# A change to a kernel

A Trainium2 kernel in Tile for eight cores. Each change is traced through the code before it is run; then its result is given, and at the end why.

## The inputs

From the reference program:

~~~python
kernel_name = 'mk_xattn_seq_d2_seqx_r8_cdd753'
_drawn_inputs = setup_float32
~~~

## The kernel

This version passes the check below.

~~~python
from concourse import mybir
import concourse.bass as bass
from concourse.masks import make_identity
AF = mybir.ActivationFunctionType
ALU = mybir.AluOpType
AX = mybir.AxisListType
BF = mybir.dt.bfloat16
FH = mybir.dt.float16
F32 = mybir.dt.float32
ET = mybir.EngineType
def input_shard_spec():
    c = ("core_a", "core_b", "hbm")
    return {"x": (c, None, None), "ctx_2048": (c, None, None)}
def kernel(tc, ins, outs):
    with tc.sbuf_pool(name="sb", bufs=1) as sb, tc.psum_pool(name="ps", bufs=1) as ps:
        with tc.manual_schedule(engines={ET.PE, ET.Activation, ET.DVE, ET.Pool, ET.SP}):
            _body(tc, ins, outs, sb, ps)
def _body(tc, ins, outs, sb, ps):
    nc = tc.nc
    ins = {k: v[tuple(slice(None) for _ in v.shape)] for k, v in ins.items()}
    P0 = "L0_xattn_"
    P1 = "L1_xattn_"
    V, A, G, PE, SP = nc.vector, nc.scalar, nc.gpsimd, nc.tensor, nc.sync
    def T(shape, dt, name):
        return sb.tile(shape, dt, name=name)
    def bank(i, name, shape=None, dt=F32):
        shape = shape or (128, 512)
        return ps.tile(list(shape), dt, name=name, tag=f"b{i}")
    def mm(o, l, r, start=False, stop=False):
        PE.matmul(o, l, r, start=start, stop=stop, skip_group_check=True)
    def mms(lst, start=True, stop=True):
        n = len(lst)
        for i, (o, l, r) in enumerate(lst):
            mm(o, l, r, start and i == 0, stop and i == n - 1)
    def v2(ap):
        return ap.rearrange("p (a t) -> p a t", a=2)
    xin = ins["x"][0]
    ctx = ins["ctx_2048"][0]
    def load_vec(eng, name, src, n, dt=BF):
        t = T([128, n], dt, name)
        with nc.allow_non_contiguous_dma(reason="small vector"):
            eng.dma_start(out=t[:], in_=src.rearrange("(a p) -> p a", p=128))
        return t
    def load_T(name, src):
        r, c = src.shape
        t = T([128, c // 128, r], BF, name)
        SP.dma_start_transpose(t[:], src)
        return t
    dmy = T([128, 512], BF, "dmy")
    V.memset(dmy[:], 0.0)
    def fill(t, n, cols=512):
        for _ in range(n):
            mm(t[:, 0:cols], dmy[:, 0:128], dmy[:, 0:cols], True, True)
    A.preload_act_table(AF.Abs_reciprocal_sqrt)
    idf = T([128, 128], F32, "idf")
    make_identity(nc, idf[:])
    x = T([128, 256], BF, "x")
    SP.dma_start(out=x[:], in_=xin)
    mw1 = T([128, 2, 160], BF, "mw1")
    A.dma_start(out=mw1[:], in_=ins[P0 + "maa_w1"].rearrange("(a p) c -> p a c", p=128))
    ln1w = load_vec(SP, "ln1w", ins[P0 + "ln1_w"], 2)
    ln1b = load_vec(A, "ln1b", ins[P0 + "ln1_b"], 2)
    mxf = load_vec(G, "mxf", ins[P0 + "maa_x"], 2, F32)
    prev = T([128, 2, 2], BF, "prev")
    with nc.allow_non_contiguous_dma(reason="small vector"):
        G.dma_start(out=prev[:], in_=ctx[0:2].rearrange("r (a p) -> p r a", p=128))
    w2f = T([128, 256], BF, "w2f")
    G.dma_start(out=w2f[:], in_=ins[P0 + "maa_w2"][0:4].flatten_outer_dims())
    eps = T([128, 1], F32, "eps")
    V.memset(eps[:], 1e-5)
    xB = T([128, 128], FH, "xB")
    V.memset(xB[:], 0.0)
    V.memset(xB[32:33, :], 1.0)
    hsel = T([128, 16], BF, "hsel")
    with nc.allow_low_precision(reason="exact 0/1"):
        V.tensor_reduce(hsel[:], idf[:].rearrange("p (h d) -> p h d", d=8), AX.X, ALU.add)
    blk = T([128, 128], BF, "blk")
    V.tensor_copy(blk[:].rearrange("p (h d) -> p h d", d=8), hsel[:, :, None].to_broadcast([128, 16, 8]))
    idb = T([128, 128], BF, "idb")
    V.tensor_copy(idb[:], idf[:])
    Cm = T([128, 128], BF, "Cm")
    ob = T([128, 128], BF, "ob")
    idh = T([128, 128], FH, "idh")
    V.tensor_copy(idh[:], idf[:])
    w2B = T([128, 5, 256], BF, "w2B")
    V.memset(w2B[:], 0.0)
    msk = T([128, 4], F32, "msk")
    V.tensor_reduce(msk[:], idf[:].rearrange("p (f c) -> p f c", f=4), AX.X, ALU.add)
    R = T([128, 1032], BF, "R")
    A.activation(R[:, 0:1024].rearrange("p (d m) -> p d m", d=8), blk[:, None, :].to_broadcast([128, 8, 128]), AF.Copy, scale=-0.125)
    sel = T([128, 8, 128], BF, "sel")
    A.activation(sel[:].rearrange("p d (h k) -> p d h k", k=8),
                 idb[:].rearrange("p (h d) -> p d h", d=8)[:, :, :, None].to_broadcast([128, 8, 16, 8]), AF.Copy)
    dw1 = T([128, 2, 128], BF, "dw1")
    dw2 = T([128, 256], BF, "dw2")
    Cx = T([128, 2, 257], BF, "Cx")
    V.memset(ob[:], 0.0078125)
    wext = [T([128, 4, 128], F32, f"wext{i}") for i in range(2)]
    for i in range(2):
        V.memset(wext[i][:, :, 0:1], 0.0)
    WvT = load_T("WvT", ins[P0 + "Wv"])
    WkT = load_T("WkT", ins[P0 + "Wk"])
    WrT = load_T("WrT", ins[P0 + "Wr"])
    WgT = load_T("WgT", ins[P0 + "Wg"])
    G.dma_start(out=w2B[0:32, 4, :], in_=ins[P0 + "maa_w2"][4])
    G.dma_start(out=w2B[32:33, :, :], in_=ins[P0 + "maa_stack"].rearrange("(o f) e -> o f e", o=1))
    with nc.allow_non_contiguous_dma(reason="small rows"):
        G.dma_start(out=dw1[:, :, 0:64], in_=ins[P0 + "decay_w1"].rearrange("(a p) c -> p a c", p=128))
    G.dma_start(out=dw2[0:64, :], in_=ins[P0 + "decay_w2"])
    tdec = load_vec(G, "tdec", ins[P0 + "time_decay"], 2)
    s0 = T([128, 2, 8], BF, "s0")
    with nc.allow_non_contiguous_dma(reason="state"):
        G.dma_start(out=s0[:], in_=ctx[2:10, :].flatten().rearrange("(T p d) -> p T d", p=128, d=8))
    uvec = load_vec(G, "uvec", ins[P0 + "faaaa"].flatten(), 2, F32)
    W1o = T([128, 1024], BF, "W1o")
    G.dma_start(out=W1o[:], in_=ins[P1 + "Wo"])
    ln2w = load_vec(G, "ln2w", ins[P0 + "ln2_w"], 2)
    ln2b = load_vec(G, "ln2b", ins[P0 + "ln2_b"], 2)
    gnw = load_vec(G, "gnw", ins[P0 + "gn_w"], 2, F32)
    gnb = load_vec(G, "gnb", ins[P0 + "gn_b"], 2, F32)
    u = T([128, 256], BF, "u")
    G.dma_start(out=u[:], in_=ctx)
    fmk = load_vec(G, "fmk", ins[P0 + "ffn_maa_k"], 2)
    def load_n(name, src):
        t = T([128, 2, 256], BF, name)
        SP.dma_start(out=t[:], in_=src.rearrange("(c p) e -> p c e", p=128))
        return t
    Won = load_n("Won", ins[P0 + "Wo"])
    Frn = load_n("Frn", ins[P0 + "ffn_Wr"])
    Fvn = load_n("Fvn", ins[P0 + "ffn_Wv"])
    FkT = load_T("FkT", ins[P0 + "ffn_Wk"])
    Wi = [load_T(f"Wi{c}", ins[P1 + f"Winj{c}"]) for c in range(2)]
    Wq = [load_T("Wq0", ins[P1 + "Wqkv0"]), T([128, 1, 3072], BF, "Wq1")]
    for lo, hi in ((0, 2048), (2048, 3072)):
        SP.dma_start_transpose(Wq[1][:, :, lo:hi], ins[P1 + "Wqkv1"][lo:hi])
    pt = bank(0, "pt")
    fill(pt, 8)
    st = T([128, 6], F32, "st")
    mv = T([128, 2], F32, "mv")
    rs = T([128, 1], F32, "rs")
    V.tensor_scalar(R[:].rearrange("p (d r) -> p d r", r=129)[:, :, 0:128].rearrange("p d (h e) -> p d h e", e=8)[:, :, :, 0],
                    hsel[:, None, :].to_broadcast([128, 8, 16]), 0.875, None, ALU.mult)
    V.bn_stats(st[:], x[:])
    V.bn_aggr(mv[:], st[:])
    A.activation(rs[:], mv[:, 1:2], AF.Abs_reciprocal_sqrt, bias=eps[:])
    bc = T([128, 128], BF, "bc")
    V.scalar_tensor_tensor(bc[:], blk[:], -0.125, idb[:], ALU.mult, ALU.add)
    xh = T([128, 256], FH, "xh")
    V.tensor_scalar(xh[:], x[:], mv[:, 0:1], rs[:], ALU.subtract, ALU.mult)
    V.memset(dw1[:, :, 64:128], 0.0)
    V.memset(dw2[64:128, :], 0.0)
    xe = T([128, 2, 130], FH, "xe")
    V.tensor_copy(xe[:, :, 1], prev[:, 1, :])
    mB = T([128, 2, 160], FH, "mB")
    A.preload_act_table(AF.Exp)
    for e in range(2):
        A.activation(mB[:, e, :], mw1[:, e, :], AF.Copy, scale=mxf[:, e:e + 1])
    nm = T([128, 1], F32, "nm")
    A.activation(nm[:], mv[:, 0:1], AF.Copy, scale=-1.0)
    xc = T([128, 256], FH, "xc")
    A.activation(xc[:], x[:], AF.Identity, bias=nm[:])
    mms([(pt[:, e * 128:(e + 1) * 128], xh[:, e * 128:(e + 1) * 128], idh[:]) for e in range(2)])
    for e in range(2):
        V.tensor_scalar(xe[:, e, 2:130], pt[:, e * 128:(e + 1) * 128], ln1w[:, e:e + 1], ln1b[:, e:e + 1], ALU.mult, ALU.add)
    cur = [xe[:, e, 2:130] for e in range(2)]
    sx = T([128, 2, 128], FH, "sx")
    V.tensor_tensor(sx[:], xe[:, :, 1:129], xe[:, :, 2:130], ALU.subtract)
    pl = bank(1, "pl")
    fill(pl, 3, 256)
    ln = [(pl[0:(128, 32)[o], o * 128:(o + 1) * 128], w_[:, e, o * 128:min(160, o * 128 + 128)], s_[e])
          for w_, s_ in ((mw1, cur), (mB, [sx[:, 0, :], sx[:, 1, :]])) for o in range(2) for e in range(2)]
    mms(ln)
    xA = T([128, 128], FH, "xA")
    A.activation(xA[:], pl[:, 0:128], AF.Tanh)
    A.activation(xB[0:32, :], pl[0:32, 128:256], AF.Tanh)
    w2A = T([128, 4, 256], BF, "w2A")
    for f in (1, 2, 0, 3):
        V.tensor_scalar(w2A[:, f, :], w2f[:], msk[:, f:f + 1], None, ALU.mult)
    V.tensor_scalar(Cm[:], idf[:], -0.0078125, None, ALU.add)
    V.memset(Cx[:].rearrange("p a b -> p (a b)")[:, 128:385], -0.001953125)
    V.memset(Cx[:, :, 256:257], 0.001953125)
    for c in range(2):
        V.tensor_scalar(Cx[:, c, c * 128:(c + 1) * 128], idf[:], 0.5, -0.001953125, ALU.mult, ALU.add)
    pw = bank(0, "pw")
    mms([(pw[:, 0:128], dw1[:, e, :], cur[e]) for e in range(2)], stop=False)
    def feat(pf, WT, src, start, stop):
        mms([(pf[:, o * 128:(o + 1) * 128], WT[:, e, o * 128:(o + 1) * 128], src[e]) for o in range(2) for e in range(2)], start, stop)
    xm = {}
    def pm_mm(f, b):
        pm = bank(b, f"pm{f}")
        l = []
        for e in range(2):
            o = pm[:, e * 128:(e + 1) * 128]
            if f < 4:
                l.append((o, w2A[:, f, e * 128:(e + 1) * 128], xA[:]))
            l.append((o, w2B[:, f, e * 128:(e + 1) * 128], xB[:]))
        mms(l)
        return pm
    def xm_tt(f, pm):
        t = T([128, 2, 128], FH, f"xm{f}")
        V.tensor_tensor(t[:], v2(pm[:, 0:256]), sx[:], ALU.mult)
        xm[f] = [t[:, e, :] for e in range(2)]
    pvT = bank(5, "pvT")
    feat(pvT, WvT, cur, True, False)
    pm1 = pm_mm(1, 2)
    pm2 = pm_mm(2, 3)
    pm0 = pm_mm(0, 4)
    pkT = bank(6, "pkT")
    feat(pkT, WkT, cur, True, False)
    xm_tt(1, pm1)
    xm_tt(2, pm2)
    xm_tt(0, pm0)
    mms([(pw[:, 0:128], dw1[:, e, :], xm[1][e]) for e in range(2)], start=False)
    dwT = T([128, 128], FH, "dwT")
    A.activation(dwT[:], pw[:, 0:128], AF.Tanh)
    pm3 = pm_mm(3, 2)
    xm_tt(3, pm3)
    ae = [T([128, 8, 128], BF, f"ae{i}") for i in range(2)]
    for i in range(2):
        V.tensor_copy(ae[i][:, :, 0], s0[:, i, :])
    feat(pvT, WvT, xm[2], False, True)
    vT = T([128, 2, 128], FH, "vT")
    A.copy(vT[:], v2(pvT[:, 0:256]))
    blkU = T([128, 2, 128], BF, "blkU")
    for i in range(2):
        A.activation(blkU[:, i, :], blk[:], AF.Copy, scale=uvec[:, i:i + 1])
    pm4 = pm_mm(4, 4)
    xm_tt(4, pm4)
    feat(pkT, WkT, xm[0], False, True)
    kT = T([128, 2, 128], FH, "kT")
    V.tensor_copy(kT[:], v2(pkT[:, 0:256]))
    pw2 = bank(1, "pw2")
    mms([(pw2[:, i * 128:(i + 1) * 128], dw2[:, i * 128:(i + 1) * 128], dwT[:]) for i in range(2)])
    e1 = T([128, 2, 128], F32, "e1")
    A.activation(e1[:, 0, :], pw2[:, 0:128], AF.Exp, bias=tdec[:, 0:1])
    def vexp(c, b):
        Ti, dh = c // 2, c % 2
        pv = bank(b, f"pv{c}")
        mms([(pv[:, d * 128:(d + 1) * 128], sel[:, dh * 4 + d, :], vT[:, Ti, :]) for d in range(4)])
        return pv
    pv0 = vexp(0, 0)
    A.activation(wext[0][:, :, 1:128], e1[:, 0:1, 0:127].to_broadcast([128, 4, 127]), AF.Exp, scale=-1.0)
    pv1 = vexp(1, 3)
    prT = bank(7, "prT")
    feat(prT, WrT, cur, True, False)
    feat(prT, WrT, xm[3], False, True)
    V.tensor_tensor(ae[0][:, 0:4, 1:128], pv0[:].rearrange("p (d t) -> p d t", d=4)[:, :, 0:127],
                    kT[:, 0:1, 0:127].to_broadcast([128, 4, 127]), ALU.mult)
    ve = {}
    def ve_copy(c, pv):
        ve[c] = T([128, 4, 128], BF, f"ve{c}")
        A.copy(ve[c][:], pv[:].rearrange("p (d t) -> p d t", d=4))
    def ae_tt(eng, c):
        Ti, dh = c // 2, c % 2
        eng.tensor_tensor(ae[Ti][:, dh * 4:dh * 4 + 4, 1:128], ve[c][:, :, 0:127],
                          kT[:, Ti:Ti + 1, 0:127].to_broadcast([128, 4, 127]), ALU.mult)
    ve_copy(1, pv1)
    pv2 = vexp(2, 5)
    pv3 = vexp(3, 0)
    rT = T([128, 2, 128], BF, "rT")
    A.copy(rT[:], v2(prT[:, 0:256]))
    ve_copy(2, pv2)
    A.activation(e1[:, 1, :], pw2[:, 128:256], AF.Exp, bias=tdec[:, 1:2])
    A.activation(wext[1][:, :, 1:128], e1[:, 1:2, 0:127].to_broadcast([128, 4, 127]), AF.Exp, scale=-1.0)
    S = {}
    pr = {}
    def scan(c):
        Ti, dh = c // 2, c % 2
        S[c] = T([128, 4, 128], BF, f"S{c}")
        V.tensor_tensor_scan(S[c][:].rearrange("p a b -> p (a b)"), wext[Ti][:].rearrange("p a b -> p (a b)"),
                             ae[Ti][:, dh * 4:dh * 4 + 4, :].rearrange("p a b -> p (a b)"), 0.0, ALU.mult, ALU.add)
    def prod(c):
        pr[c] = T([128, 4, 128], BF, f"pr{c}")
        V.tensor_tensor(pr[c][:], S[c][:], rT[:, c // 2:c // 2 + 1, :].to_broadcast([128, 4, 128]), ALU.mult)
    patt = [bank(6 + i, f"patt{i}") for i in range(2)]
    def red(c):
        Ti, dh = c // 2, c % 2
        for d in range(4):
            o = (dh * 4 + d) * 128
            mm(patt[Ti][:, 0:128], R[:, o:o + 128], pr[c][:, d, :], start=(dh == 0 and d == 0), stop=(c == 3 and d == 3))
    ae_tt(G, 1)
    ae_tt(G, 2)
    scan(0)
    prod(0)
    pg = bank(2, "pg")
    feat(pg, WgT, cur, True, False)
    feat(pg, WgT, xm[4], False, True)
    ve_copy(3, pv3)
    rk = T([128, 2, 128], BF, "rk")
    G.tensor_tensor(rk[:], rT[:], kT[:], ALU.mult)
    ae_tt(G, 3)
    th = T([128, 256], F32, "th")
    A.activation(th[:], pg[:, 0:256], AF.Tanh, scale=0.5)
    A.preload_act_table(AF.Abs_reciprocal_sqrt)
    scan(1)
    scan(2)
    prod(1)
    prod(2)
    pn = [bank((1, 5)[i], f"pn{i}") for i in range(2)]
    pwo = [bank((0, 3)[e], f"pwo{e}") for e in range(2)]
    pFr = bank(4, "pFr")
    for e in range(2):
        mms([(pwo[e][:, 0:257], Won[:, c, e * 128:(e + 1) * 128], Cx[:, c, :]) for c in range(2)])
    def wT(pt_, Wn):
        mms([(pt_[:, (e * 2 + c) * 128:(e * 2 + c + 1) * 128], Wn[:, c, e * 128:(e + 1) * 128], idb[:]) for c in range(2) for e in range(2)])
    red(0)
    wT(pFr, Frn)
    pc = bank(5, "pc")
    mms([(pc[:, i * 128:(i + 1) * 128], blkU[:, i, :], rk[:, i, :]) for i in range(2)])
    cx = T([128, 2, 128], FH, "cx")
    A.copy(cx[:], v2(pc[:, 0:256]))
    cv = T([128, 2, 128], BF, "cv")
    G.tensor_tensor(cv[:], cx[:], vT[:], ALU.mult)
    fmr = load_vec(G, "fmr", ins[P0 + "ffn_maa_r"], 2)
    fk1 = T([128, 2, 256], BF, "fk1")
    G.tensor_tensor(fk1[:], FkT[:], fmk[:, :, None].to_broadcast([128, 2, 256]), ALU.mult)
    rwf = load_vec(G, "rwf", ins[P1 + "r_w_bias"].flatten(), 8, F32)
    bof = load_vec(G, "bof", ins[P1 + "bo"], 1, F32)
    xe2 = T([128, 2, 130], FH, "xe2")
    G.tensor_tensor(xe2[:, :, 1], prev[:, 0, :], ln2b[:], ALU.subtract)
    FrT = T([128, 2, 256], BF, "FrT")
    A.copy(FrT[:].rearrange("p a b -> p (a b)"), pFr[:])
    fr1 = T([128, 2, 256], BF, "fr1")
    G.tensor_tensor(fr1[:], FrT[:], fmr[:, :, None].to_broadcast([128, 2, 256]), ALU.mult)
    fill(pn[0], 2)
    red(1)
    red(2)
    fill(pn[0], 2)
    mm(patt[0][:, 0:128], bc[:], cv[:, 0, :], stop=True)
    mm(patt[1][:, 0:128], bc[:], cv[:, 1, :])
    WoW = [T([128, 2, 257], FH, f"WoW{i}") for i in range(2)]
    def wow(i, e):
        A.activation(WoW[i][:, e, :], pwo[e][:, 0:257], AF.Copy, scale=(gnw, gnb)[i][:, e:e + 1])
    sq = T([128, 2, 128], BF, "sq")
    rg = T([128, 2, 128], F32, "rg")
    pgn = T([128, 2, 128], F32, "pgn")
    agT = T([128, 2, 128], FH, "agT")
    g2T = T([128, 2, 128], FH, "g2T")
    def gn_var(i):
        A.activation(sq[:, i, :], patt[i][:, 0:128], AF.Square)
        mm(pn[i][:, 0:128], blk[:], sq[:, i, :], True, True)
        A.activation(rg[:, i, :], pn[i][:, 0:128], AF.Abs_reciprocal_sqrt, bias=eps[:], scale=0.125)
    def out_proj(i, e, t, stop=False):
        for o in range(2):
            mm(pxc[:, o * 128:(o + 1) * 128], WoW[i][:, e, o * 128:(o + 1) * 128], t)
        mm(px1[:, 0:256], t, WoW[i][:, e, 0:256])
        mm(px1[:, 0:256], t, WoW[i][:, e, 256:257].to_broadcast([128, 256]), stop=stop)
    def gn_out(i):
        V.tensor_tensor(agT[:, i, :], pgn[:, i, :], rg[:, i, :], ALU.mult)
        out_proj(0, i, agT[:, i, :], i == 1)
    scan(3)
    prod(3)
    wow(1, 0)
    wow(1, 1)
    gn_var(0)
    wow(0, 0)
    wow(0, 1)
    fill(pn[1], 1)
    red(3)
    px1 = bank(1, "px1")
    pxc = bank(4, "pxc")
    mms([(pxc[:, o * 128:(o + 1) * 128], xc[:, o * 128:(o + 1) * 128], idh[:]) for o in range(2)], stop=False)
    V.scalar_tensor_tensor(g2T[:].rearrange("p a b -> p (a b)"), th[:], 1.0, pg[:, 0:256], ALU.add, ALU.mult)
    V.tensor_tensor(pgn[:, 0, :], patt[0][:, 0:128], g2T[:, 0, :], ALU.mult)
    gn_var(1)
    mm(px1[:, 0:256], idb[:], x[:], start=True)
    WoC = T([128, 8, 128], FH, "WoC")
    pwc = [bank(6 + i, f"pwc{i}") for i in range(2)]
    def woc(i):
        for n in range(4):
            o = (i * 4 + n) * 128
            mm(pwc[i][:, n * 128:(n + 1) * 128], W1o[:, o:o + 128], Cm[:], n == 0, n == 3)
    for e in range(2):
        out_proj(1, e, g2T[:, e, :])
    gn_out(0)
    V.tensor_tensor(pgn[:, 1, :], patt[1][:, 0:128], g2T[:, 1, :], ALU.mult)
    woc(0)
    pFv = bank(0, "pFv")
    wT(pFv, Fvn)
    FvT = T([128, 2, 256], BF, "FvT")
    A.copy(FvT[:].rearrange("p a b -> p (a b)"), pFv[:])
    gn_out(1)
    V.tensor_copy(WoC[:, 0:4, :], pwc[0][:].rearrange("p (n o) -> p n o", n=4))
    woc(1)
    V.tensor_copy(WoC[:, 4:8, :], pwc[1][:].rearrange("p (n o) -> p n o", n=4))
    mxs = []
    for p in range(2):
        m = T([128, 2, 128], BF, f"mx{p}")
        G.memset(m[:], 0.0)
        mxs.append(m)
    v1 = T([128, 2, 16, 65], FH, "v1")
    G.memset(v1[:, :, :, 64:65], 1.0)
    hot = T([128, 128], BF, "hot")
    G.memset(hot[:], 0.0)
    G.memset(hot[0:1, :], 1.0)
    G.memset(hot[64:65, :], 1.0)
    def uc(c):
        return u[:, c * 128:(c + 1) * 128]
    pj = {}
    def qk_u(p, b=6):
        pj[p] = bank(b, f"pq{p}")
        l = []
        for w in range(2):
            o0 = w * 1024 + p * 128
            l += [(pj[p][:, w * 256 + c * 128:w * 256 + (c + 1) * 128], Wi[c][:, 0, o0:o0 + 128], uc(c)) for c in range(2)]
        mms(l, stop=False)
    sqx = T([128, 2, 128], BF, "sqx")
    rs2 = T([128, 128], F32, "rs2")
    A.activation(sqx[:], v2(pxc[:, 0:256]), AF.Square)
    pk = bank(3, "pk")
    prr = bank(5, "prr")
    mms([(pk[:, o * 128:(o + 1) * 128], FkT[:, e, o * 128:(o + 1) * 128], ln2b[:, e:e + 1].to_broadcast([128, 128])) for e in range(2) for o in range(2)], stop=False)
    mms([(prr[:, 0:256], ln2b[:, e:e + 1].to_broadcast([128, 128]), FrT[:, e, :]) for e in range(2)], stop=False)
    pvar = bank(2, "pvar")
    fill(pvar, 1)
    mms([(pvar[:, 0:128], ob[:], sqx[:, e, :]) for e in range(2)])
    A.activation(rs2[:], pvar[:, 0:128], AF.Abs_reciprocal_sqrt, bias=eps[:], scale=0.5)
    A.preload_act_table(AF.Exp)
    for e in range(2):
        V.scalar_tensor_tensor(xe2[:, e, 2:130], pxc[:, e * 128:(e + 1) * 128], ln2w[:, e:e + 1], rs2[:], ALU.mult, ALU.mult)
    cur2 = [xe2[:, e, 2:130] for e in range(2)]
    sx2 = T([128, 2, 128], FH, "sx2")
    V.tensor_tensor(sx2[:], xe2[:, :, 1:129], xe2[:, :, 2:130], ALU.subtract)
    fill(pvar, 2)
    mms([(pk[:, o * 128:(o + 1) * 128], FkT[:, e, o * 128:(o + 1) * 128], cur2[e]) for e in range(2) for o in range(2)], False, False)
    mms([(prr[:, 0:256], cur2[e], FrT[:, e, :]) for e in range(2)], False, False)
    mms([(pk[:, o * 128:(o + 1) * 128], fk1[:, e, o * 128:(o + 1) * 128], sx2[:, e, :]) for e in range(2) for o in range(2)], False, True)
    mms([(prr[:, 0:256], sx2[:, e, :], fr1[:, e, :]) for e in range(2)], False, True)
    kk = T([128, 2, 128], FH, "kk")
    r1 = T([128, 2, 128], FH, "r1")
    V.tensor_scalar(r1[:], v2(pk[:, 0:256]), 0.0, None, ALU.max)
    V.tensor_tensor(kk[:], r1[:], r1[:], ALU.mult)
    thr = T([128, 256], F32, "thr")
    A.activation(thr[:], prr[:, 0:256], AF.Tanh, scale=0.5)
    pq0 = [bank(6, "pq0"), bank(7, "pk0")]
    for w in range(2):
        mms([(pq0[w][:, c * 128:(c + 1) * 128], Wi[c][:, 0, w * 1024:w * 1024 + 128], uc(c)) for c in range(2)], stop=False)
    qk_u(1, 2)
    pkv = bank(4, "pkv")
    mms([(pkv[:, 0:256], kk[:, e, :], FvT[:, e, :]) for e in range(2)])
    pvv = {}
    def v_u(hf, c, b):
        pvv[hf, c] = bank(b, f"pvv{hf}{c}")
        o0 = 2048 + hf * 512
        mm(pvv[hf, c][:], uc(c), Wi[c][:, 0, o0:o0 + 512], start=True)
    v_u(0, 0, 3)
    v_u(0, 1, 5)
    tmp = T([128, 256], F32, "tmp")
    V.scalar_tensor_tensor(tmp[:], thr[:], 1.0, pkv[:, 0:256], ALU.add, ALU.mult)
    z = T([128, 256], FH, "z")
    V.scalar_tensor_tensor(z[:], tmp[:], 0.5, px1[:, 0:256], ALU.mult, ALU.add)
    zb = T([128, 256], FH, "zb")
    G.tensor_scalar(zb[:], z[:], bof[:], None, ALU.add)
    every = T([128, 8, 256], BF, "every")
    mine = T([128, 256], BF, "mine")
    def zc(c):
        return z[:, c * 128:(c + 1) * 128]
    qT, kT1 = {}, {}
    attn = T([128, 8, 2, 128], FH, "attn")
    attT = T([128, 8, 256], FH, "attT")
    def qk_z(p):
        l = []
        for w in range(2):
            o0 = w * 1024 + p * 128
            l += [(pj[p][:, w * 256 + c * 128:w * 256 + (c + 1) * 128], Wq[c][:, 0, o0:o0 + 128], zc(c)) for c in range(2)]
        mms(l, start=False)
    def q_evac(p):
        qT[p] = T([128, 256], FH, f"q{p}")
        A.activation(qT[p][:], pj[p][:, 0:256], AF.Identity, bias=rwf[:, p:p + 1])
    def k_evac(p):
        kT1[p] = T([128, 256], FH, f"k{p}")
        V.tensor_scalar(kT1[p][:], pj[p][:, 256:512], 0.125, None, ALU.mult)
    def v_z(hf, c):
        o0 = 2048 + hf * 512
        mm(pvv[hf, c][:], zc(c), Wq[c][:, 0, o0:o0 + 512], stop=True)
    def v_evac(hf, c):
        A.copy(v1[:, c, hf * 8:(hf + 1) * 8, 0:64], pvv[hf, c][:].rearrange("p (h d) -> p h d", d=64))
    s1b, s2b, po, mT, Pt, pmx, ptt = {}, {}, {}, {}, {}, {}, {}
    def s1(p):
        s1b[p] = [bank((4, 7)[par] if p == 1 else par, f"s1_{p}_{par}") for par in range(2)]
        for it in range(2):
            for par in range(2):
                r0 = par * 64
                mm(s1b[p][par][:, it * 256:(it + 1) * 256], qT[p][r0:r0 + 64, it * 128:(it + 1) * 128], kT1[p][r0:r0 + 64, :], it == 0, it == 1)
    def maxes(p):
        with nc.allow_low_precision(reason="max rounded to bf16"):
            for par in range(2):
                V.tensor_reduce(mxs[p % 2][:, :, 64 * par], s1b[p][par][:].rearrange("p (i j) -> p i j", i=2), AX.X, ALU.max, negate=True)
    def tm(p):
        pmx[p] = bank(2, f"pmx{p}", (128, 2, 128), BF)
        for it in range(2):
            PE.transpose(pmx[p][:, it, :], mxs[p % 2][:, it, :], idb[:])
    def tm_evac(eng, p):
        mT[p] = T([128, 2, 128], BF, f"mT{p}")
        (A.copy if eng is A else V.tensor_copy)(mT[p][:], pmx[p][:])
    def s2_main(p):
        s2b[p] = [bank(par if p == 7 else (3, 5)[par], f"s2_{p}_{par}") for par in range(2)]
        for jt in range(2):
            for par in range(2):
                r0 = par * 64
                mm(s2b[p][par][:, jt * 256:(jt + 1) * 256], kT1[p][r0:r0 + 64, jt * 128:(jt + 1) * 128], qT[p][r0:r0 + 64, :], jt == 0)
    def s2_shift(p):
        for par in range(2):
            r0 = par * 64
            mm(v2(s2b[p][par][:]), hot[r0:r0 + 64, :],
               mT[p][r0:r0 + 64].rearrange("p a b -> p (a b)")[:, None, :].to_broadcast([64, 2, 256]), stop=True)
    def s2(p):
        s2_main(p)
        s2_shift(p)
    def exps(p):
        for par in range(2):
            Pt[2 * p + par] = T([128, 2, 256], BF, f"P{2 * p + par}")
            A.activation(Pt[2 * p + par][:], v2(s2b[p][par][:]), AF.Exp)
    def pv(p):
        po[p] = bank(2 if p == 6 else 4, f"po{p}")
        n = 0
        for par in range(2):
            h = 2 * p + par
            for it in range(2):
                o = (it * 2 + par) * 65
                for jt in range(2):
                    mm(po[p][:, o:o + 65], Pt[h][:, jt, it * 128:(it + 1) * 128], v1[:, jt, h, :], n == 0, n == 7)
                    n += 1
    def norm(p):
        ov = po[p][:, 0:260].rearrange("p (g d) -> p g d", d=65)
        rc = T([128, 4], F32, f"rc{p}")
        V.reciprocal(rc[:], ov[:, :, 64])
        V.tensor_tensor(attn[:, p].rearrange("p i (h d) -> p (i h) d", d=64), ov[:, :, 0:64], rc[:, :, None].to_broadcast([128, 4, 64]), ALU.mult)
    def pv_half(p, par):
        t = po[p, par] = bank((3, 5)[par], f"po{p}_{par}")
        for it in range(2):
            for jt in range(2):
                mm(t[:, it * 65:it * 65 + 65], Pt[2 * p + par][:, jt, it * 128:(it + 1) * 128], v1[:, jt, 2 * p + par, :], it + jt == 0, it + jt == 2)
    def norm_half(p, par):
        ov = po[p, par][:, 0:130].rearrange("p (g d) -> p g d", d=65)
        rc = T([128, 2], F32, f"rc{p}_{par}")
        V.reciprocal(rc[:], ov[:, :, 64])
        V.tensor_tensor(attn[:, p, :, par * 64:par * 64 + 64], ov[:, :, 0:64], rc[:, :, None].to_broadcast([128, 2, 64]), ALU.mult)
    def ptr(p):
        ptt[p] = bank({5: 4, 7: 0}.get(p, 7), f"ptr{p}", (128, 2, 128), FH)
        for it in range(2):
            PE.transpose(ptt[p][:, it, :], attn[:, p, it, :], idh[:])
    def ptr_evac(p):
        (V.tensor_copy if p >= 4 else A.copy)(v2(attT[:, p, :]), ptt[p][:])
    def collective_ctx():
        return tc.collective(replica_groups=[list(range(8))], shared_outs=[every[:]], sems=4)
    with collective_ctx() as cc:
        recv = cc.sems
        for w in range(2):
            mms([(pq0[w][:, c * 128:(c + 1) * 128], Wq[c][:, 0, w * 1024:w * 1024 + 128], zc(c)) for c in range(2)], start=False)
        qk_z(1)
        qT[0] = T([128, 256], FH, "q0")
        A.activation(qT[0][:], pq0[0][:, 0:256], AF.Identity, bias=rwf[:, 0:1])
        kT1[0] = T([128, 256], FH, "k0")
        V.tensor_scalar(kT1[0][:], pq0[1][:, 0:256], 0.125, None, ALU.mult)
        def py_mm(n):
            mm(py[:, 0:256], WoC[:, n, :], attT[:, n, :], stop=(n == 7))
        q_evac(1)
        k_evac(1)
        v_z(0, 0)
        s1(0)
        maxes(0)
        v_evac(0, 0)
        qk_u(2)
        qk_z(2)
        k_evac(2)
        q_evac(2)
        s1(1)
        v_z(0, 1)
        v_evac(0, 1)
        maxes(1)
        tm(0)
        tm_evac(A, 0)
        v_u(1, 0, 3)
        v_z(1, 0)
        v_evac(1, 0)
        qk_u(3)
        qk_z(3)
        k_evac(3)
        q_evac(3)
        s1(2)
        maxes(2)
        v_u(1, 1, 4)
        v_z(1, 1)
        for s in range(1, 7):
            if 4 <= s + 2 < 8:
                q_evac(s + 2)
            if s >= 4:
                ptr_evac(s - 4)
            s2(s - 1)
            tm(s)
            exps(s - 1)
            tm_evac(A, s)
            if s == 1:
                v_evac(1, 1)
            if s + 3 < 8:
                qk_u(s + 3)
                qk_z(s + 3)
                k_evac(s + 3)
            if s >= 3:
                ptr(s - 3)
            if s >= 2:
                pv(s - 2)
                norm(s - 2)
            if s == 6:
                py = bank(6, "py")
                mm(py[:, 0:256], Cm[:], zb[:], start=True)
                for n in range(3):
                    py_mm(n)
            if s + 2 < 8:
                s1(s + 2)
                maxes(s + 2)
        ptr_evac(3)
        s2_main(6)
        tm(7)
        tm_evac(A, 7)
        s2_shift(6)
        pv(5)
        norm(5)
        s2(7)
        exps(6)
        exps(7)
        A.preload_act_table(AF.Abs_reciprocal_sqrt)
        ptr(4)
        ptr_evac(4)
        py_mm(3)
        ptr(5)
        ptr_evac(5)
        pv(6)
        norm(6)
        pv_half(7, 0)
        py_mm(4)
        py_mm(5)
        norm_half(7, 0)
        ptr(6)
        pv_half(7, 1)
        norm_half(7, 1)
        ptr_evac(6)
        pvr = bank(2, "pvr")
        fill(pvr, 1)
        ptr(7)
        ptr_evac(7)
        py_mm(6)
        fill(pvr, 1)
        py_mm(7)
        fill(pvr, 1)
        sq3 = T([128, 256], BF, "sq3")
        A.activation(sq3[:], py[:, 0:256], AF.Square)
        mm(pvr[:, 0:256], ob[:], sq3[:], True, True)
        rs3 = T([128, 256], F32, "rs3")
        A.activation(rs3[:], pvr[:, 0:256], AF.Abs_reciprocal_sqrt, bias=eps[:])
        V.tensor_tensor(mine[:], py[:, 0:256], rs3[:], ALU.mult)
        for h in range(4):
            r = slice(h * 32, h * 32 + 32)
            cc.remote_dma_broadcast_einops(every[r], mine[r], remote_sem=recv[h], repeat="R p f -> S p R f")
        for h in range(4):
            cc.wait_inc(recv[h], 16, acquire=[every[h * 32:h * 32 + 32]])
    for h in range(4):
        r = slice(h * 32, h * 32 + 32)
        SP.dma_start(out=outs[0][:, r, :].rearrange("b p l -> p b l"), in_=every[r])
~~~

## The check

Each version is built for the chip and then run in the instruction-level simulator with its race detector on. The run must end, and the outputs must be finite and agree with the reference within bounds. A version can fail by a data race, a semaphore race, a deadlock, NaN or inf, wrong values, a read of memory that it has not written, or a refusal by the build. The simulator fills memory that was never written with NaN and refuses most reads of bytes that still belong to an earlier tile. Tile gives a tile its slot at its first write; tiles of one tag take their slots in the order in which the code first writes them, while other ready work may be reordered; a deadlock over slots is found when the kernel is built.

## Change 1, to the kernel above

~~~diff
--- before.py
+++ after.py
@@ -63,7 +63,7 @@
     mxf = load_vec(G, "mxf", ins[P0 + "maa_x"], 2, F32)
     prev = T([128, 2, 2], BF, "prev")
     with nc.allow_non_contiguous_dma(reason="small vector"):
-        G.dma_start(out=prev[:], in_=ctx[0:2].rearrange("r (a p) -> p r a", p=128))
+        SP.dma_start(out=prev[:], in_=ctx[0:2].rearrange("r (a p) -> p r a", p=128))
     w2f = T([128, 256], BF, "w2f")
     G.dma_start(out=w2f[:], in_=ins[P0 + "maa_w2"][0:4].flatten_outer_dims())
     eps = T([128, 1], F32, "eps")
@@ -121,6 +121,7 @@
     u = T([128, 256], BF, "u")
     G.dma_start(out=u[:], in_=ctx)
     fmk = load_vec(G, "fmk", ins[P0 + "ffn_maa_k"], 2)
+    fmr = load_vec(G, "fmr", ins[P0 + "ffn_maa_r"], 2)
     def load_n(name, src):
         t = T([128, 2, 256], BF, name)
         SP.dma_start(out=t[:], in_=src.rearrange("(c p) e -> p c e", p=128))
@@ -311,21 +312,15 @@
     A.copy(cx[:], v2(pc[:, 0:256]))
     cv = T([128, 2, 128], BF, "cv")
     G.tensor_tensor(cv[:], cx[:], vT[:], ALU.mult)
-    fmr = load_vec(G, "fmr", ins[P0 + "ffn_maa_r"], 2)
     fk1 = T([128, 2, 256], BF, "fk1")
     G.tensor_tensor(fk1[:], FkT[:], fmk[:, :, None].to_broadcast([128, 2, 256]), ALU.mult)
+    xe2 = T([128, 2, 130], FH, "xe2")
+    G.tensor_tensor(xe2[:, :, 1], prev[:, 0, :], ln2b[:], ALU.subtract)
     rwf = load_vec(G, "rwf", ins[P1 + "r_w_bias"].flatten(), 8, F32)
     bof = load_vec(G, "bof", ins[P1 + "bo"], 1, F32)
-    xe2 = T([128, 2, 130], FH, "xe2")
-    G.tensor_tensor(xe2[:, :, 1], prev[:, 0, :], ln2b[:], ALU.subtract)
-    FrT = T([128, 2, 256], BF, "FrT")
-    A.copy(FrT[:].rearrange("p a b -> p (a b)"), pFr[:])
-    fr1 = T([128, 2, 256], BF, "fr1")
-    G.tensor_tensor(fr1[:], FrT[:], fmr[:, :, None].to_broadcast([128, 2, 256]), ALU.mult)
     fill(pn[0], 2)
     red(1)
     red(2)
-    fill(pn[0], 2)
     mm(patt[0][:, 0:128], bc[:], cv[:, 0, :], stop=True)
     mm(patt[1][:, 0:128], bc[:], cv[:, 1, :])
     WoW = [T([128, 2, 257], FH, f"WoW{i}") for i in range(2)]
@@ -336,51 +331,52 @@
     pgn = T([128, 2, 128], F32, "pgn")
     agT = T([128, 2, 128], FH, "agT")
     g2T = T([128, 2, 128], FH, "g2T")
-    def gn_var(i):
-        A.activation(sq[:, i, :], patt[i][:, 0:128], AF.Square)
-        mm(pn[i][:, 0:128], blk[:], sq[:, i, :], True, True)
-        A.activation(rg[:, i, :], pn[i][:, 0:128], AF.Abs_reciprocal_sqrt, bias=eps[:], scale=0.125)
     def out_proj(i, e, t, stop=False):
         for o in range(2):
             mm(pxc[:, o * 128:(o + 1) * 128], WoW[i][:, e, o * 128:(o + 1) * 128], t)
         mm(px1[:, 0:256], t, WoW[i][:, e, 0:256])
         mm(px1[:, 0:256], t, WoW[i][:, e, 256:257].to_broadcast([128, 256]), stop=stop)
-    def gn_out(i):
-        V.tensor_tensor(agT[:, i, :], pgn[:, i, :], rg[:, i, :], ALU.mult)
-        out_proj(0, i, agT[:, i, :], i == 1)
     scan(3)
     prod(3)
     wow(1, 0)
     wow(1, 1)
-    gn_var(0)
+    A.activation(sq[:, 0, :], patt[0][:, 0:128], AF.Square)
     wow(0, 0)
+    mm(pn[0][:, 0:128], blk[:], sq[:, 0, :], True, True)
+    fill(pn[1], 1)
+    A.activation(rg[:, 0, :], pn[0][:, 0:128], AF.Abs_reciprocal_sqrt, bias=eps[:], scale=0.125)
     wow(0, 1)
-    fill(pn[1], 1)
     red(3)
     px1 = bank(1, "px1")
     pxc = bank(4, "pxc")
-    mms([(pxc[:, o * 128:(o + 1) * 128], xc[:, o * 128:(o + 1) * 128], idh[:]) for o in range(2)], stop=False)
     V.scalar_tensor_tensor(g2T[:].rearrange("p a b -> p (a b)"), th[:], 1.0, pg[:, 0:256], ALU.add, ALU.mult)
     V.tensor_tensor(pgn[:, 0, :], patt[0][:, 0:128], g2T[:, 0, :], ALU.mult)
-    gn_var(1)
+    A.activation(sq[:, 1, :], patt[1][:, 0:128], AF.Square)
+    mms([(pxc[:, o * 128:(o + 1) * 128], xc[:, o * 128:(o + 1) * 128], idh[:]) for o in range(2)], stop=False)
     mm(px1[:, 0:256], idb[:], x[:], start=True)
+    mm(pn[1][:, 0:128], blk[:], sq[:, 1, :], True, True)
+    A.activation(rg[:, 1, :], pn[1][:, 0:128], AF.Abs_reciprocal_sqrt, bias=eps[:], scale=0.125)
+    out_proj(1, 0, g2T[:, 0, :])
+    V.tensor_tensor(agT[:, 0, :], pgn[:, 0, :], rg[:, 0, :], ALU.mult)
+    V.tensor_tensor(pgn[:, 1, :], patt[1][:, 0:128], g2T[:, 1, :], ALU.mult)
+    out_proj(1, 1, g2T[:, 1, :])
+    out_proj(0, 0, agT[:, 0, :])
+    V.tensor_tensor(agT[:, 1, :], pgn[:, 1, :], rg[:, 1, :], ALU.mult)
+    FrT = T([128, 2, 256], BF, "FrT")
+    A.copy(FrT[:].rearrange("p a b -> p (a b)"), pFr[:])
+    fr1 = T([128, 2, 256], BF, "fr1")
+    G.tensor_tensor(fr1[:], FrT[:], fmr[:, :, None].to_broadcast([128, 2, 256]), ALU.mult)
     WoC = T([128, 8, 128], FH, "WoC")
     pwc = [bank(6 + i, f"pwc{i}") for i in range(2)]
     def woc(i):
         for n in range(4):
             o = (i * 4 + n) * 128
             mm(pwc[i][:, n * 128:(n + 1) * 128], W1o[:, o:o + 128], Cm[:], n == 0, n == 3)
-    for e in range(2):
-        out_proj(1, e, g2T[:, e, :])
-    gn_out(0)
-    V.tensor_tensor(pgn[:, 1, :], patt[1][:, 0:128], g2T[:, 1, :], ALU.mult)
     woc(0)
+    V.tensor_copy(WoC[:, 0:4, :], pwc[0][:].rearrange("p (n o) -> p n o", n=4))
+    out_proj(0, 1, agT[:, 1, :], True)
     pFv = bank(0, "pFv")
-    wT(pFv, Fvn)
     FvT = T([128, 2, 256], BF, "FvT")
-    A.copy(FvT[:].rearrange("p a b -> p (a b)"), pFv[:])
-    gn_out(1)
-    V.tensor_copy(WoC[:, 0:4, :], pwc[0][:].rearrange("p (n o) -> p n o", n=4))
     woc(1)
     V.tensor_copy(WoC[:, 4:8, :], pwc[1][:].rearrange("p (n o) -> p n o", n=4))
     mxs = []
@@ -412,9 +408,10 @@
     mms([(pk[:, o * 128:(o + 1) * 128], FkT[:, e, o * 128:(o + 1) * 128], ln2b[:, e:e + 1].to_broadcast([128, 128])) for e in range(2) for o in range(2)], stop=False)
     mms([(prr[:, 0:256], ln2b[:, e:e + 1].to_broadcast([128, 128]), FrT[:, e, :]) for e in range(2)], stop=False)
     pvar = bank(2, "pvar")
-    fill(pvar, 1)
     mms([(pvar[:, 0:128], ob[:], sqx[:, e, :]) for e in range(2)])
     A.activation(rs2[:], pvar[:, 0:128], AF.Abs_reciprocal_sqrt, bias=eps[:], scale=0.5)
+    wT(pFv, Fvn)
+    A.copy(FvT[:].rearrange("p a b -> p (a b)"), pFv[:])
     A.preload_act_table(AF.Exp)
     for e in range(2):
         V.scalar_tensor_tensor(xe2[:, e, 2:130], pxc[:, e * 128:(e + 1) * 128], ln2w[:, e:e + 1], rs2[:], ALU.mult, ALU.mult)
~~~

### Trace

1. The diff, hunk by hunk.
   - The `prev` load moves from the `G` queue to `SP`, with the same tile and source.
   - `fmr` is loaded earlier, right after `fmk`, still on `G`.
   - The `xe2` column write moves above the `rwf` and `bof` loads. `FrT`, `fr1` and one `fill(pn[0], 2)` leave this place.
   - `gn_var` and `gn_out` are opened up. `sq`, `rg`, `agT`, `pgn` and the `out_proj` calls are reordered, touching banks 1 (`pn[0]`, `px1`), 4 (`pFr`, `pxc`), 5 (`pn[1]`) and 6/7 (`patt`).
   - `A.copy(FrT..., pFr[:])` and `fr1` now stand after `out_proj(0, 0, ...)`.
   - `wT(pFv, Fvn)` and the `FvT` copy move behind `rs2`, with `pFv` in bank 0. `fill(pvar, 1)` goes.

2. `prev` on `SP`: the read `V.tensor_copy(xe[:, :, 1], prev[:, 1, :])` is a data dependency on the load, which Tile turns into a wait. No transpose or cast is involved: `ctx` goes into a BF tile as `u` does. If the source were not BF, a cast would need the Pool queue. `x` is loaded from `ins["x"]` on `SP` into BF and `ctx` feeds `prev`; the printed `_drawn_inputs = setup_float32` does not state the device dtype of `ctx`. Transposing loads of weights into BF on `SP` suggest 2-byte inputs, so no fault is shown here.

3. `fmr` earlier: its first reader is the `fr1` multiply, later in the `G` queue. The name is now defined once, before use. `xe2` column 1 reads `prev` and `ln2b`, both loaded before. Its next reader is `sx2`. Closed.

4. The removed `fill(pn[0], 2)` and `fill(pvar, 1)`: is either the first writer of something read? `pn[0]` is fully written in columns 0:128 by `mm(pn[0][:, 0:128], blk[:], sq[:, 0, :], True, True)` before `rg` reads those columns. `pvar` is written by `mms` with start on its first matmul, then read in 0:128. The later `fill(pvar, 2)` still follows the `rs2` read. Nothing depends on the removed fills.

5. Bank 1 tenants: `pw2`, then `pn[0]`, then `px1`. The last reader of `pn[0]` is the `rg[:, 0, :]` activation, which precedes `mm(px1[:, 0:256], idb[:], x[:], start=True)` in the code. That activation waits on the `pn[0]` matmul, placed earlier on PE. No circle here.

6. Bank 5 tenants: `pv2`, `pc`, `pn[1]`, then `prr`. `pc` is last read by `A.copy(cx[:], ...)`, before `fill(pn[1], 1)` is written. `prr` is first written after the `rg[:, 1, :]` read. In order.

7. Bank 4 tenants around the change: `pm4`, `pFr`, `pxc`, `pkv`. `pFr` is first written by `wT(pFr, Frn)`. Its only reader is
   `A.copy(FrT[:].rearrange("p a b -> p (a b)"), pFr[:])`.
   `pxc = bank(4, "pxc")` carries the same tag `b4` in a pool with `bufs=1`, so its first write needs the one slot that `pFr` holds until that copy has run. In the old code the copy stood well above that first write. Where is it now?

8. The new order of the relevant lines is:
   - ACT: `A.activation(sq[:, 1, :], patt[1]...)`
   - PE: `mms([(pxc[...], xc[...], idh[:]) ...], stop=False)`, the first write of `pxc`
   - PE: `mm(px1..., idb[:], x[:], start=True)`
   - PE: `mm(pn[1][:, 0:128], blk[:], sq[:, 1, :], True, True)`
   - ACT: `A.activation(rg[:, 1, :], pn[1][:, 0:128], ...)`
   - PE: `out_proj(1, 0, ...)`, `out_proj(1, 1, ...)` and `out_proj(0, 0, ...)`
   - ACT: `A.copy(FrT..., pFr[:])`

   So the first write of the new tenant comes before the last read of the old one.

9. Is that only a delay, with ACT reaching the copy by itself? The body runs under `tc.manual_schedule(engines={ET.PE, ET.Activation, ...})`, which names both engines, so their instruction order is the written one. The Trainium skill's PSUM page states that the ScalarE queue is strict FIFO and that matmuls start and complete in program order; only weight loads are pulled ahead.
   - PE stands at the first `pxc` matmul, waiting for the bank 4 slot, hence for the `FrT` copy.
   - ACT finishes `sq[:, 1, :]` and stands at `rg[:, 1, :]`, waiting for the `pn[1]` matmul that writes the variance from `sq[:, 1, :]`.
   - That matmul sits on PE behind the `pxc` matmuls.
   - The `FrT` copy sits on ACT behind `rg[:, 1, :]`.

   The circle is `pxc` matmul, `FrT` copy, `rg[:, 1, :]`, `pn[1]` matmul, `pxc` matmul.

10. Could an earlier write let ACT pass? `fill(pn[1], 1)` does write `pn[1]` earlier, but the read must follow the latest writer of those columns before it, the `blk` matmul, so the fill does not release `rg[:, 1, :]`. Could `pxc` take another slot? The tag `b4` has one buffer, and all eight tags name one bank each. The circle holds.

11. The remaining places, briefly. `agT`, `pgn` and `g2T` are each written before the matching `out_proj`. `px1` gets its start matmul before the first `out_proj`, and `out_proj(0, 1, agT[:, 1, :], True)` closes it. Bank 6 passes from `patt[0]` to `pwc[0]` after the `pgn[:, 0, :]` read. Bank 0 passes from `pwo[0]` to `pFv` after both `wow` reads, and `FvT` is written before the `pkv` matmuls. None of these fails.

12. Weighing: one fault is found, the bank 4 circle. It does not depend on timing, since it follows from the order of two in-order queues and one single-buffer slot. Tile finds a slot deadlock while the kernel is being built, before any value could be compared. The forecast is a deadlock over the `b4` slot between `pFr` and `pxc`. The residual doubt is a builder that would hoist the `FrT` copy despite the manual schedule.

Verdict before the run: it deadlocks (chance of passing: 5 in 100).

### Result

The version deadlocked.

~~~text
concourse.bass_interp.DeadlockException: Deadlock detected!
Tile pxc_483 (needed by I-487, InstMatmult from kernel.py::30) is waiting for a slot of tag 'b4' of pool 'ps' (bufs=1); all of that tag's slots are held by pFr_419.
If the tiles on a line above must be live at the same time, raise bufs= for their tag or give some of them another tag.
Core 0, ins I-488, InstMatmult from kernel.py::30 deadlocked waiting for instruction I-487, InstMatmult from kernel.py::30 to start in instruction I-488
Core 0, ins I-489, InstMatmult from kernel.py::30 deadlocked waiting for instruction I-488, InstMatmult from kernel.py::30 to start in instruction I-489
Core 0, ins I-491, InstActivation from kernel.py::358 deadlocked waiting for instruction I-490, InstMatmult from kernel.py::30 to complete in instruction I-491
Core 0, ins I-494, InstMatmult from kernel.py::30 deadlocked waiting for instruction I-489, InstMatmult from kernels/kernel.
~~~

## Trying a fix

Steps 7 to 9 found it: I-487 and I-488 are the `pxc` matmuls, I-489 the `px1` start, I-490 the `pn[1]` variance matmul and I-491 `rg[:, 1, :]`. Slot `b4` stays with pFr_419 because its copy follows I-491. The message is cut at I-494.

~~~diff
--- before.py
+++ after.py
@@ -353,4 +353,6 @@
     V.tensor_tensor(pgn[:, 0, :], patt[0][:, 0:128], g2T[:, 0, :], ALU.mult)
     A.activation(sq[:, 1, :], patt[1][:, 0:128], AF.Square)
+    FrT = T([128, 2, 256], BF, "FrT")
+    A.copy(FrT[:].rearrange("p a b -> p (a b)"), pFr[:])
     mms([(pxc[:, o * 128:(o + 1) * 128], xc[:, o * 128:(o + 1) * 128], idh[:]) for o in range(2)], stop=False)
     mm(px1[:, 0:256], idb[:], x[:], start=True)
@@ -363,6 +365,4 @@
     out_proj(0, 0, agT[:, 0, :])
     V.tensor_tensor(agT[:, 1, :], pgn[:, 1, :], rg[:, 1, :], ALU.mult)
-    FrT = T([128, 2, 256], BF, "FrT")
-    A.copy(FrT[:].rearrange("p a b -> p (a b)"), pFr[:])
     fr1 = T([128, 2, 256], BF, "fr1")
     G.tensor_tensor(fr1[:], FrT[:], fmr[:, :, None].to_broadcast([128, 2, 256]), ALU.mult)
~~~

The copy now follows `sq[:, 1, :]` and precedes `rg[:, 1, :]` on ACT. It needs only the earlier `wT(pFr, Frn)` matmuls, while `sq[:, 1, :]` needs `red(3)`, also earlier on PE, so bank 4 is freed. `fr1` may stay late. The patch adds no tile. Banks 0, 1, 5, 6 and 7 change hands after their last reads. The remaining risk is a fault in the moved `prev` load or the delayed `FvT` work. Chance of passing: 91 in 100.

The patched version passed the check.

The pass confirms that no slot circle is left and no second fault shows in this check; the patched version was not run on a chip. The patch cures the fault for the check. It gives up one part of the change: the `FrT` copy stands before `rg[:, 1, :]` again, and the `pxc` matmuls wait for it. `fr1` stays late. The copy could also stand just before `A.activation(sq[:, 1, :]`, which no run tested.

## Why change 1 failed

The deciding rule is one slot per tag, from `bufs=1`, together with engines that follow the written order, from `manual_schedule`: the last read of the old tenant may not stand behind an instruction that needs work queued after the new tenant's first write. Before the change, the `FrT` copy stood ahead of both the `pxc` matmuls and `gn_var(1)`, and that order protected bank 4.

On a chip. The build stops while the instructions are being ordered, so no program exists and nothing reaches a chip.

The trace in hindsight. The forecast before the run was right, and by the true cause. Steps 7 to 9 decided it, and they hold. The tenant lists in steps 5 and 6 leave out the earlier tenants `pl` (bank 1) and `pvT` (bank 5), which changes nothing.

Step 2 rested on a guess about the dtype of `ctx`. The patched version keeps the `SP` load of `prev` and passes, so that doubt closes for this check. The residual doubt in step 12, a builder that hoists the copy, is settled: the build stopped.

To carry over. When a change under `manual_schedule` moves the last read of a tile whose tag has one slot, or the first write of the slot's next tenant, check that this read still comes before the next tenant's first write, or at least that neither the read itself nor anything ahead of it on its own engine needs work queued behind that write.
